# A change to a kernel

A Trainium2 kernel in Tile for eight cores. Each change is traced through the code before it is run; then its result is given, and at the end why.

## The inputs

From the reference program:

~~~python
kernel_name = 'mk_hybrid_d1_jaxref_r4_d764dd'
~~~

The reference program's inputs, by name, type and shape, before any split over the cores:

~~~text
L0_attn_a_x: bfloat16 [2, 2048, 256]
L0_attn_a_W_qkv: bfloat16 [256, 768]
L0_attn_a_b_qkv: bfloat16 [768]
L0_attn_a_ln_w: bfloat16 [256]
L0_attn_a_ln_b: bfloat16 [256]
L0_attn_b_W_q: bfloat16 [256, 256]
L0_attn_b_b_q: bfloat16 [256]
L0_attn_b_W_k: bfloat16 [256, 256]
L0_attn_b_b_k: bfloat16 [256]
L0_attn_b_W_v: bfloat16 [256, 256]
L0_attn_b_b_v: bfloat16 [256]
L0_attn_b_W_o: bfloat16 [256, 256]
L0_attn_b_b_o: bfloat16 [256]
L0_ffn_Wg: bfloat16 [256, 8]
L0_ffn_bg: bfloat16 [8]
L0_ffn_W1: bfloat16 [8, 256, 512]
L0_ffn_b1: bfloat16 [8, 512]
L0_ffn_W2: bfloat16 [8, 512, 256]
L0_ffn_b2: bfloat16 [8, 256]
~~~

## The kernel

This version passes the check below. Lines that stand in the diff are not repeated here, as marked.

~~~python
import ml_dtypes
import numpy as np
import concourse.bass as bass
import concourse.tile as tile
from concourse import mybir
BF = mybir.dt.bfloat16
F32 = mybir.dt.float32
U32 = mybir.dt.uint32
ALU = mybir.AluOpType
ACTF = mybir.ActivationFunctionType
AX = mybir.AxisListType
T = 2048
D = 256
C = 256
E = 8
H = 512
def input_shard_spec():
    return {}
def _tables():
    a = np.arange(128)[:, None]
    b = np.arange(128)[None, :]
    band = ((b >= a - 64) & (b <= a - 1)).astype(np.float32) / 128.0
    tri = np.zeros((128, 128), np.float32)
    tri[:64, :64] = (b >= a)[:64, :64] / 128.0
    ident = np.eye(128, dtype=np.float32)
    blk = (a // 16 == b // 16).astype(np.float32)
    blk17 = np.repeat((a // 16 == np.arange(8)[None, :]).astype(np.float32), 17, axis=1)
# ... lines 28 to 54 stand in the diff
        nc.scalar.preload_act_table_set("gelu_and_others")
# ... lines 56 to 74 stand in the diff
        bva = cp.tile([128, D], BF, name="bva")
        bvb = cp.tile([128, D], BF, name="bvb")
        bob = cp.tile([128, D], BF, name="bob")
        bgb = cp.tile([128, E], BF, name="bgb")
# ... lines 79 to 117 stand in the diff
        blk = shared[:, 384:512]
        blk17 = shared[:, 512:648]
        ones = cp.tile([1, 128], BF, name="ones")
        nc.vector.memset(ones[:], 1.0)
        warm = cp.tile([128, 256], BF, name="warm")
        nc.vector.memset(warm[:], 0.0)
        sBs = [cp.tile([64, 128], BF, name=f"sB{i}") for i in range(2)]
        for sb in sBs:
            nc.gpsimd.memset(sb[:], 0.0)
        mhalf = cp.tile([128, 2], F32, name="mhalf")
        nc.vector.memset(mhalf[:], -0.5)
        bvd = cp.tile([128, 2, D], F32, name="bvd")
        def warm_up(n):
# ... lines 131 to 141 stand in the diff
                pt = ps_m.tile([128, 2, D], BF, name="pt_w", tag="m")
                for k in range(2):
                    for o in range(2):
                        nc.tensor.transpose(
                            pt[:, k, 128 * o : 128 * o + 128], wraw[:, i, o, 128 * k : 128 * k + 128], ident
                        )
                nc.vector.tensor_copy(wT[:, i], pt[:])
                yield
        def evac(eng, dst, src):
            if eng == "act":
                nc.scalar.copy(dst, src)
            else:
                nc.vector.tensor_copy(dst, src)
        def ln_stats(srcs, tag):
            n = len(srcs)
            mv = wp.tile([128, n, 2], F32, name="mv", tag="mv" + tag)
            rs = wp.tile([128, n], F32, name="rs", tag="rs" + tag)
            bs = wp.tile([128, n, 6], F32, name="bs", tag="bs" + tag)
            for i, s in enumerate(srcs):
                nc.vector.bn_stats(bs[:, i], s)
            for i in range(n):
                nc.vector.bn_aggr(mv[:, i], bs[:, i])
            nc.vector.tensor_scalar_add(rs[:], mv[:, :, 1], 1e-5)
            nc.gpsimd.tensor_tensor(rs[:], rs[:], mhalf[:, 0:n], ALU.pow)
            return mv, rs
        def normalize(dst, src, mv, rs, i):
            nc.vector.tensor_scalar(dst, src, mv[:, i, 0:1], rs[:, i : i + 1], ALU.subtract, ALU.mult)
# ... lines 169 to 180 stand in the diff
            xns = []
            for n in range(2):
# ... lines 183 to 200 stand in the diff
                pq = ps_m.tile([128, C], F32, name="pq", tag="m")
                for k in range(2):
                    nc.tensor.matmul(
# ... lines 204 to 213 stand in the diff
                        pk[:], wqkv[:, k, 256 + 128 * j : 384 + 128 * j], xnT[:, k, b, :],
# ... lines 215 to 223 stand in the diff
                m = 128 if n < 2 else 64
                pv = ps_m.tile([128, D], F32, name="pv", tag="m")
                for k in range(2):
                    nc.tensor.matmul(
                        pv[0:m], xnT[:, k, b, 128 * n : 128 * n + m], wqkv[:, k, 512:768],
                        start=(k == 0), stop=(k == 1),
# ... lines 230 to 235 stand in the diff
                for k in range(2):
                    nc.tensor.matmul(
                        sc[:, 0:128], kT[:, k, 128 * n : 128 * n + 128], qT[:, k, 128 * n : 128 * n + 128],
                        start=(k == 0), stop=(k == 1),
                    )
                for k in range(2):
                    nc.tensor.matmul(
# ... lines 243 to 262 stand in the diff
                self.xT = wp.tile([128, 2, C], BF, name="xT")
                self.G = wp.tile([128, 2, 8], F32, name="G")
# ... lines 265 to 271 stand in the diff
                        nc.tensor.matmul(
                            pl[:, n], xT[:, k, 128 * n : 128 * n + 128], wg[:, k], start=(k == 0), stop=(k == 1)
                        )
                lg = wp.tile([128, 2, 8], F32, name="lg")
                nc.vector.tensor_tensor(lg[:], pl[:], bgb[:].unsqueeze(1).broadcast_to([128, 2, 8]), ALU.add)
                top = wp.tile([128, 2, 8], F32, name="top")
                idx = wp.tile([128, 2, 8], U32, name="idx")
                d = wp.tile([128, 2, 8], F32, name="d")
                for n in range(2):
                    nc.vector.max(top[:, n], lg[:, n])
                nc.vector.tensor_tensor(d[:], top[:], top[:, :, 0:1].broadcast_to([128, 2, 8]), ALU.subtract)
                th = wp.tile([128, 2, 8], F32, name="th")
                nc.scalar.activation(th[:], d[:], ACTF.Tanh, scale=0.1)
                for n in range(2):
# ... lines 286 to 291 stand in the diff
                nc.vector.tensor_scalar(ex[:], ex[:], 2.0, -1.0, ALU.mult, ALU.add)
                z = wp.tile([128, 2], F32, name="z")
                nc.vector.reduce_sum(z[:], ex[:], axis=AX.X)
                den = wp.tile([128, 2], F32, name="den")
                nc.vector.scalar_tensor_tensor(den[:], z[:], 1e-9, ex[:, :, 1], ALU.mult, ALU.add)
                nc.vector.tensor_scalar_add(den[:], den[:], 1.0)
# ... lines 298 to 313 stand in the diff
            def bias2(self):
                pg = ps_m.tile([8, 2, 128], BF, name="pg", tag="m")
                for n in range(2):
# ... lines 317 to 326 stand in the diff
                for jp in range(2):
                    ph = ps_h.tile([128, 2, C], F32, name="ph", tag="ph")
                    for j in range(2):
                        hb = 2 * jp + j
                        for k in range(2):
                            nc.tensor.matmul(
                                ph[:, j], w1[:, e, k, 128 * hb : 128 * hb + 128], self.xT[:, k],
                                start=(k == 0), stop=(k == 1),
                            )
                    for j in range(2):
                        hb = 2 * jp + j
# ... lines 338 to 367 stand in the diff
            for g in range(2):
                nc.gpsimd.tensor_copy(vv[:, :, g, 128:129], dec[:, 0:2].unsqueeze(2))
            kf = wp.tile([128, 2, D], BF, name="kf")
            for n in range(2):
                pkv = ps_m.tile([128, 2, D], F32, name="pkv", tag="m")
                for k in range(2):
                    nc.tensor.matmul(
                        pkv[:, 0], xT[:, k, 128 * n : 128 * n + 128], wT[:, 1, k, :], start=(k == 0), stop=False
                    )
                nc.tensor.matmul(pkv[:, 0], ones[:], bkr[:], start=False, stop=True)
                for k in range(2):
# ... lines 379 to 385 stand in the diff
                )
            yield
            pkk = ps_m.tile([128, 2, 129], F32, name="pkk", tag="m")
            for g in range(2):
                for n in range(2):
                    nc.tensor.matmul(
                        pkk[:, g], kf[:, n, 128 * g : 128 * g + 128], vv[:, n, g], start=(n == 0), stop=(n == 1)
                    )
            tm = wp.tile([128, 2, 128], F32, name="tm")
            nc.vector.tensor_tensor(
                tm[:], pkk[:, :, 0:128], blk.unsqueeze(1).broadcast_to([128, 2, 128]), ALU.mult
            )
            nc.vector.tensor_copy(comp[b][:, :, 16:17], pkk[:, :, 128:129])
            nc.vector.reduce_sum(
# ... lines 400 to 405 stand in the diff
                for k in range(2):
# ... lines 407 to 415 stand in the diff
                kv[:].rearrange("p g e -> p (g e)"), kvall[b][:].rearrange("p r f -> p f r"), axis=AX.X
            )
            kvb = wp.tile([128, 2, 136], BF, name="kvb")
            nc.vector.tensor_tensor(
                kvb[:].rearrange("p g (h e) -> p g h e", e=17),
# ... lines 421 to 426 stand in the diff
                for g in range(2):
                    nc.tensor.matmul(
# ... lines 429 to 449 stand in the diff
                for g in range(2):
                    nc.tensor.matmul(
                        po[:], oT[:, g, 128 * n : 128 * n + 128], wT[:, 3, g, :], start=(g == 0), stop=(g == 1)
# ... lines 453 to 516 stand in the diff
~~~

## The check

Each version is built for the chip and then run in the instruction-level simulator with its race detector on. The run must end, and the outputs must be finite and agree with the reference within bounds. A version can fail by a data race, a semaphore race, a deadlock, NaN or inf, wrong values, a read of memory that it has not written, or a refusal by the build. The simulator fills memory that was never written with NaN and refuses most reads of bytes that still belong to an earlier tile. Tile gives a tile its slot at its first write; tiles of one tag take their slots in the order in which the code first writes them, while other ready work may be reordered; a deadlock over slots is found when the kernel is built.

## Change 1, to the kernel above

~~~diff
--- before.py
+++ after.py
@@ -28,27 +28,26 @@
     shared = np.concatenate([ident, band, tri, blk, blk17], axis=1).astype(ml_dtypes.bfloat16)
     first = band.copy()
     first[:64] = 0.0
-    mask0 = np.stack([first] + [band] * 7).astype(ml_dtypes.bfloat16)
+    mask0 = np.stack([first] + [band] * 7)
     n = np.arange(8)[:, None] * C + np.arange(C)[None, :]
     dec = np.exp(-n.astype(np.float64) / T)
     decp = np.ascontiguousarray(dec.reshape(8, 2, 128).transpose(0, 2, 1)).astype(np.float32)
     decp = np.concatenate([decp, (1e-6 / decp.astype(np.float64)).astype(np.float32)], axis=2)
-    iota = np.tile(np.arange(8, dtype=np.float32)[None, :], (128, 1))
-    return shared, mask0, decp, iota
+    iota = np.tile(np.arange(8, dtype=np.float32)[None, None, :], (8, 128, 1))
+    mine = np.concatenate([decp, iota, mask0.astype(np.float32)], axis=2)
+    return shared, np.ascontiguousarray(mine)
 def kernel(tc, ins, outs):
     nc = tc.nc
     x = ins["L0_attn_a_x"]
     out = outs[0]
-    shared_np, mask0_np, decp_np, iota_np = _tables()
+    shared_np, mine_np = _tables()
     shared_d = nc.inline_tensor(shared_np, name="c_shared")
-    mask0_d = nc.inline_tensor(mask0_np, name="c_mask0")
-    decp_d = nc.inline_tensor(decp_np, name="c_dec")
-    iota_d = nc.inline_tensor(iota_np, name="c_iota")
+    mine_d = nc.inline_tensor(mine_np, name="c_mine")
     from contextlib import ExitStack
     with ExitStack() as st:
         cp = st.enter_context(tc.sbuf_pool(name="const", bufs=1))
         wp = st.enter_context(tc.sbuf_pool(name="work", bufs=2))
-        hp = st.enter_context(tc.sbuf_pool(name="hid", bufs=3))
+        hp = st.enter_context(tc.sbuf_pool(name="hid", bufs=9))
         ps_h = st.enter_context(tc.psum_pool(name="psh", bufs=2))
         ps_o = st.enter_context(tc.psum_pool(name="pso", bufs=2))
         ps_m = st.enter_context(tc.psum_pool(name="psm", bufs=4))
@@ -56,19 +55,19 @@
         pid = nc.sync.partition_id()
         row0 = pid * C
         haloff = ((pid + 7) % 8) * C + 192
-        xs = cp.tile([128, 2, 2, D], BF, name="xs")
+        xs = [cp.tile([128, 2, D], BF, name=f"xs{b}") for b in range(2)]
         halo = cp.tile([128, D], BF, name="halo")
         wqkv = cp.tile([128, 2, 768], BF, name="wqkv")
         shared = cp.tile([128, 648], BF, name="shared")
-        mask0 = cp.tile([128, 128], BF, name="mask0")
-        brow = cp.tile([48, 128], BF, name="brow")
-        dec = cp.tile([128, 4], F32, name="dec")
+        mine = cp.tile([128, 140], F32, name="mine")
+        dec, iota, mask0 = mine[:, 0:4], mine[:, 4:12], mine[:, 12:140]
+        browa = cp.tile([6, 128], BF, name="browa")
+        brow = cp.tile([34, 128], BF, name="brow")
         wg = cp.tile([128, 2, E], BF, name="wg")
         w1 = cp.tile([128, E, 2, H], BF, name="w1")
         w2 = cp.tile([128, E, 4, D], BF, name="w2")
         b2 = cp.tile([8, D], BF, name="b2")
         wraw = cp.tile([128, 4, 2, D], BF, name="wraw")
-        iota = cp.tile([128, 8], F32, name="iota")
         bkr = cp.tile([1, D], BF, name="bkr")
         lnw = cp.tile([128, D], BF, name="lnw")
         lnb = cp.tile([128, D], BF, name="lnb")
@@ -79,39 +78,37 @@
         def bcast(name, n, lo=0):
             return ins[name][:].unsqueeze(0)[:, lo : lo + n].broadcast_to([128, n])
         nc.scalar.dma_start(out=shared[:], in_=shared_d[:, :])
+        nc.scalar.dma_start(out=browa[0:6, :], in_=ins["L0_attn_a_b_qkv"].rearrange("(j p) -> j p", p=128))
         nc.scalar.dma_start(out=wqkv[:], in_=ins["L0_attn_a_W_qkv"].rearrange("(k p) n -> p k n", p=128))
-        nc.scalar.dma_start(out=brow[32:38, :], in_=ins["L0_attn_a_b_qkv"].rearrange("(j p) -> j p", p=128))
         nc.scalar.dma_start(out=brow[0:32, :], in_=ins["L0_ffn_b1"].rearrange("e (j p) -> (e j) p", p=128))
-        nc.scalar.dma_start(out=brow[38:40, :], in_=ins["L0_attn_b_b_q"].rearrange("(j p) -> j p", p=128))
-        nc.scalar.dma_start(out=bva[:], in_=bcast("L0_attn_a_b_qkv", D, 512))
-        nc.scalar.dma_start(out=lnw[:], in_=bcast("L0_attn_a_ln_w", D))
-        nc.scalar.dma_start(out=lnb[:], in_=bcast("L0_attn_a_ln_b", D))
+        nc.scalar.dma_start(out=brow[32:34, :], in_=ins["L0_attn_b_b_q"].rearrange("(j p) -> j p", p=128))
+        nc.gpsimd.dma_start(out=bva[:], in_=bcast("L0_attn_a_b_qkv", D, 512))
+        nc.gpsimd.dma_start(out=lnb[:], in_=bcast("L0_attn_a_ln_b", D))
+        nc.gpsimd.dma_start(out=lnw[:], in_=bcast("L0_attn_a_ln_w", D))
         for b in range(2):
             nc.sync.dma_start(
-                out=xs[:, b], in_=x[b, bass.ds(row0, C), :].rearrange("(n p) d -> p n d", p=128)
+                out=xs[b][:], in_=x[b, bass.ds(row0, C), :].rearrange("(n p) d -> p n d", p=128)
             )
             nc.sync.dma_start(out=halo[64 * b : 64 * b + 64, :], in_=x[b, bass.ds(haloff, 64), :])
-        nc.sync.dma_start(out=mask0[:], in_=mask0_d[bass.ds(pid, 1), :, :].rearrange("o p f -> p (o f)"))
-        nc.sync.dma_start(out=dec[:], in_=decp_d[bass.ds(pid, 1), :, :].rearrange("o p f -> p (o f)"))
+        nc.sync.dma_start(out=mine[:], in_=mine_d[bass.ds(pid, 1), :, :].rearrange("o p f -> p (o f)"))
         nc.sync.dma_start(out=wg[:], in_=ins["L0_ffn_Wg"].rearrange("(k p) e -> p k e", p=128))
+        nc.sync.dma_start(out=bgb[:], in_=bcast("L0_ffn_bg", E))
         for e in range(0, E, 2):
             nc.sync.dma_start(
                 out=w1[:, e : e + 2], in_=ins["L0_ffn_W1"][e : e + 2].rearrange("e (k p) h -> p e k h", p=128)
             )
             if e == 0:
-                nc.sync.dma_start(out=bgb[:], in_=bcast("L0_ffn_bg", E))
-                nc.sync.dma_start(out=iota[:], in_=iota_d[:, :])
                 nc.sync.dma_start(out=b2[:], in_=ins["L0_ffn_b2"][:, :])
             nc.sync.dma_start(
                 out=w2[:, e : e + 2], in_=ins["L0_ffn_W2"][e : e + 2].rearrange("e (k p) d -> p e k d", p=128)
             )
+        nc.sync.dma_start(out=bvb[:], in_=bcast("L0_attn_b_b_v", D))
+        nc.sync.dma_start(out=bob[:], in_=bcast("L0_attn_b_b_o", D))
+        nc.sync.dma_start(out=bkr[:], in_=ins["L0_attn_b_b_k"][:].unsqueeze(0))
         for i, nm in enumerate("qkvo"):
             nc.sync.dma_start(
                 out=wraw[:, i], in_=ins["L0_attn_b_W_" + nm].rearrange("(o p) c -> p o c", p=128)
             )
-        nc.sync.dma_start(out=bkr[:], in_=ins["L0_attn_b_b_k"][:].unsqueeze(0))
-        nc.sync.dma_start(out=bvb[:], in_=bcast("L0_attn_b_b_v", D))
-        nc.sync.dma_start(out=bob[:], in_=bcast("L0_attn_b_b_o", D))
         ident = shared[:, 0:128]
         band = shared[:, 128:256]
         tri = shared[0:64, 256:320]
@@ -131,11 +128,12 @@
             pw = ps_h.tile([128, 256], F32, name="pwarm", tag="ph")
             for i in range(n):
                 nc.tensor.matmul(pw[:], warm[:, 0:128], warm[:], start=True, stop=True)
-        bcol = cp.tile([128, 40], F32, name="bcol")
-        def bias_cols():
-            pt = ps_m.tile([128, 40], BF, name="pt_b", tag="m")
-            nc.tensor.transpose(pt[:], brow[0:40, :], ident[0:40, 0:40])
-            nc.vector.tensor_copy(bcol[:], pt[:])
+        bqk = cp.tile([128, 6], F32, name="bqk")
+        bcol = cp.tile([128, 34], F32, name="bcol")
+        def bias_cols(dst, src, n):
+            pt = ps_m.tile([128, n], BF, name="pt_b", tag="m")
+            nc.tensor.transpose(pt[:], src[:], ident[0:n, 0:n])
+            nc.vector.tensor_copy(dst[:], pt[:])
         wT = cp.tile([128, 4, 2, D], BF, name="wT")
         def weight_T():
             for i in range(4):
@@ -169,12 +167,15 @@
         xnT = cp.tile([128, 2, 2, 320], BF, name="xnT")
         def halo_ln():
             mv, rs = ln_stats([halo[:]], "h")
+            yield
             hn = wp.tile([128, D], BF, name="hn")
             normalize(hn[:], halo[:], mv, rs, 0)
+            yield
             pt = ps_m.tile([128, 2, 128], BF, name="pt_h", tag="m")
             for k in range(2):
                 nc.tensor.transpose(pt[:, k], hn[:, 128 * k : 128 * k + 128], ident)
             nc.scalar.copy(xnT[:, :, :, 0:64], pt[:].rearrange("p k (b t) -> p k b t", b=2))
+            yield
         def ln_T(srcs, dst, tag, eng):
             mv, rs = ln_stats(srcs, tag)
             yield
@@ -183,18 +184,23 @@
                 xn = wp.tile([128, D], BF, name="xn", tag=f"xn{n}{tag}")
                 normalize(xn[:], srcs[n], mv, rs, n)
                 xns.append(xn)
+            yield
             pt = ps_m.tile([128, 2, 2, 128], BF, name="pt_x", tag="m")
             for n in range(2):
                 for k in range(2):
                     nc.tensor.transpose(pt[:, k, n], xns[n][:, 128 * k : 128 * k + 128], ident)
-            evac(eng, dst, pt[:].rearrange("p k n t -> p k (n t)"))
+            ptr = pt[:].rearrange("p k n t -> p k (n t)")
+            if eng == "both":
+                nc.vector.tensor_copy(dst[:, 0], ptr[:, 0])
+                nc.scalar.copy(dst[:, 1], ptr[:, 1])
+            else:
+                evac(eng, dst, ptr)
             yield
         x1 = [cp.tile([128, 2, D], F32, name=f"x1_{b}") for b in range(2)]
         def attn_a(b, eng):
-            yield from ln_T([xs[:, b, n] for n in range(2)], xnT[:, :, b, 64:320], "a", eng)
-            xlb = wp.tile([128, 2, D], F32, name="xlb")
-            for n in range(2):
-                nc.gpsimd.tensor_tensor(xlb[:, n], xs[:, b, n], lnb[:], ALU.add)
+            yield from ln_T(
+                [xs[b][:, n] for n in range(2)], xnT[:, :, b, 64:320], "a", "both" if b == 0 else "act"
+            )
             qT = wp.tile([128, 2, C], BF, name="qT")
             kT = wp.tile([128, 2, 320], BF, name="kT")
             for j in range(2):
@@ -204,10 +210,7 @@
                         pq[:], wqkv[:, k, 128 * j : 128 * j + 128], xnT[:, k, b, 64:320],
                         start=(k == 0), stop=(k == 1),
                     )
-                if eng == "act":
-                    nc.scalar.activation(qT[:, j], pq[:], ACTF.Identity, bias=bcol[:, 32 + j : 33 + j])
-                else:
-                    nc.vector.tensor_scalar_add(qT[:, j], pq[:], bcol[:, 32 + j : 33 + j])
+                nc.scalar.activation(qT[:, j], pq[:], ACTF.Identity, bias=bqk[:, j : j + 1])
                 pk = ps_m.tile([128, 320], F32, name="pk", tag="m")
                 for k in range(2):
                     nc.tensor.matmul(
@@ -215,9 +218,9 @@
                         start=(k == 0), stop=(k == 1),
                     )
                 if eng == "act":
-                    nc.scalar.activation(kT[:, j], pk[:], ACTF.Identity, bias=bcol[:, 34 + j : 35 + j])
+                    nc.scalar.activation(kT[:, j], pk[:], ACTF.Identity, bias=bqk[:, 2 + j : 3 + j])
                 else:
-                    nc.vector.tensor_scalar_add(kT[:, j], pk[:], bcol[:, 34 + j : 35 + j])
+                    nc.vector.tensor_scalar_add(kT[:, j], pk[:], bqk[:, 2 + j : 3 + j])
             yield
             v = wp.tile([128, 3, D], BF, name="v")
             for n in range(3):
@@ -230,6 +233,9 @@
                     )
                 nc.vector.tensor_tensor(v[0:m, n], pv[0:m], bva[0:m], ALU.add)
             yield
+            xlb = wp.tile([128, 2, D], F32, name="xlb")
+            for n in range(2):
+                nc.gpsimd.tensor_tensor(xlb[:, n], xs[b][:, n], lnb[:], ALU.add)
             sAs = []
             for n in range(2):
                 sc = ps_m.tile([128, 192], F32, name="sc", tag="m")
@@ -243,20 +249,31 @@
                         sc[0:64, 128:192], kT[:, k, 128 * n + 128 : 128 * n + 192],
                         qT[:, k, 128 * n + 64 : 128 * n + 128], start=(k == 0), stop=(k == 1),
                     )
-                sA = wp.tile([128, 128], BF, name="sA")
+                sA = wp.tile([128, 128], BF, name="sA", tag=f"sA{n}")
                 sAs.append(sA)
-                nc.vector.tensor_tensor(sA[:], sc[:, 0:128], mask0[:] if n == 0 else band, ALU.mult)
+                nc.vector.tensor_tensor(sA[:], sc[:, 0:128], mask0 if n == 0 else band, ALU.mult)
                 nc.vector.tensor_tensor(sBs[n][:, 64:128], sc[0:64, 128:192], tri, ALU.mult)
             yield
+            pos, sts = [], []
             for n in range(2):
                 po = ps_m.tile([128, D], F32, name="po", tag="m")
                 nc.tensor.matmul(po[:], sAs[n][:], v[:, n], start=True, stop=False)
                 nc.tensor.matmul(po[:], sBs[n][:], v[0:64, n + 1], start=False, stop=True)
-                mv, rs = ln_stats([po[:]], f"o{n}")
-                t = wp.tile([128, D], F32, name="t_o")
-                nc.vector.scalar_tensor_tensor(t[:], po[:], mv[:, 0, 0:1], lnw[:], ALU.subtract, ALU.mult)
-                nc.vector.scalar_tensor_tensor(x1[b][:, n], t[:], rs[:, 0:1], xlb[:, n], ALU.mult, ALU.add)
-                yield
+                pos.append(po)
+            yield
+            for n in range(2):
+                sts.append(ln_stats([pos[n][:]], f"o{n}"))
+            ts = []
+            for n in range(2):
+                t = wp.tile([128, D], F32, name="t_o", tag=f"t_o{n}")
+                nc.vector.scalar_tensor_tensor(t[:], pos[n][:], sts[n][0][:, 0, 0:1], lnw[:], ALU.subtract, ALU.mult)
+                ts.append(t)
+            yield
+            for n in range(2):
+                nc.vector.scalar_tensor_tensor(
+                    x1[b][:, n], ts[n][:], sts[n][1][:, 0:1], xlb[:, n], ALU.mult, ALU.add
+                )
+            yield
         class Ffn:
             def __init__(self, src, dst):
                 self.src, self.dst, self.h = src, dst, {}
@@ -265,7 +282,7 @@
                 self.acc = wp.tile([128, 2, D], F32, name="acc")
             def pre(self, eng):
                 xT, G = self.xT, self.G
-                yield from ln_T([self.src[:, n] for n in range(2)], xT[:], "f", eng)
+                yield from ln_T(self.src, xT[:], "f", eng)
                 pl = ps_m.tile([128, 2, 8], F32, name="pl", tag="m")
                 for n in range(2):
                     for k in range(2):
@@ -286,6 +303,7 @@
                     nc.vector.max_index(idx[:, n], top[:, n], lg[:, n])
                 idf = wp.tile([128, 2, 2], F32, name="idf")
                 nc.vector.tensor_copy(idf[:], idx[:, :, 0:2])
+                yield
                 ex = wp.tile([128, 2, 8], F32, name="ex")
                 nc.vector.tensor_scalar(ex[:], th[:], -1.0, 1.0, ALU.mult, ALU.add)
                 nc.vector.reciprocal(ex[:], ex[:])
@@ -298,16 +316,17 @@
                 g = wp.tile([128, 2, 2], F32, name="g")
                 nc.vector.reciprocal(g[:, :, 0], den[:])
                 nc.vector.tensor_tensor(g[:, :, 1], g[:, :, 0], ex[:, :, 1], ALU.mult)
+                yield
                 Gb = wp.tile([128, 2, 8], BF, name="Gb")
-                for n in range(2):
-                    g2 = wp.tile([128, 8], F32, name="g2")
+                g2 = wp.tile([128, 2, 8], F32, name="g2")
+                for n in range(2):
                     nc.vector.tensor_scalar(
-                        G[:, n], iota[:], idf[:, n, 0:1], g[:, n, 0:1], ALU.is_equal, ALU.mult
+                        G[:, n], iota, idf[:, n, 0:1], g[:, n, 0:1], ALU.is_equal, ALU.mult
                     )
                     nc.vector.tensor_scalar(
-                        g2[:], iota[:], idf[:, n, 1:2], g[:, n, 1:2], ALU.is_equal, ALU.mult
-                    )
-                    nc.vector.tensor_tensor(G[:, n], G[:, n], g2[:], ALU.add)
+                        g2[:, n], iota, idf[:, n, 1:2], g[:, n, 1:2], ALU.is_equal, ALU.mult
+                    )
+                nc.vector.tensor_tensor(G[:], G[:], g2[:], ALU.add)
                 nc.gpsimd.tensor_copy(Gb[:], G[:])
                 self.Gb = Gb
                 yield
@@ -317,10 +336,12 @@
                     nc.tensor.transpose(pg[:, n], self.Gb[:, n], ident)
                 gT = wp.tile([8, 2, 128], BF, name="gT")
                 nc.vector.tensor_copy(gT[:], pg[:])
+                yield
                 pb = ps_m.tile([128, 2, D], F32, name="pb", tag="m")
                 for n in range(2):
                     nc.tensor.matmul(pb[:, n], gT[:, n], b2[:], start=True, stop=True)
                 nc.vector.tensor_tensor(self.acc[:], self.acc[:], pb[:], ALU.add)
+                yield
             def layer1(self, e):
                 hT = hp.tile([128, 4, C], BF, name="hT")
                 self.h[e] = hT
@@ -338,30 +359,28 @@
                         nc.scalar.activation(
                             hT[:, hb], ph[:, j], ACTF.Gelu, bias=bcol[:, 4 * e + hb : 4 * e + hb + 1]
                         )
-            def layer2(self, e):
-                hT = self.h.pop(e)
-                for n in range(2):
+            def layer2(self, e, ns=(0, 1)):
+                hT = self.h[e]
+                for n in ns:
                     po = ps_o.tile([128, D], F32, name="po2", tag="o")
                     for hb in range(4):
                         nc.tensor.matmul(
                             po[:], hT[:, hb, 128 * n : 128 * n + 128], w2[:, e, hb],
                             start=(hb == 0), stop=(hb == 3),
                         )
-                    o = self.dst if e == E - 1 else self.acc
-                    a = self.src if e == 0 else self.acc
-                    nc.vector.scalar_tensor_tensor(
-                        o[:, n], po[:], self.G[:, n, e : e + 1], a[:, n], ALU.mult, ALU.add
-                    )
+                    o = self.dst[n] if e == E - 1 else self.acc[:, n]
+                    a = self.src[n] if e == 0 else self.acc[:, n]
+                    nc.vector.scalar_tensor_tensor(o, po[:], self.G[:, n, e : e + 1], a, ALU.mult, ALU.add)
         x2 = [cp.tile([128, 2, D], F32, name=f"x2_{b}") for b in range(2)]
         x3 = [cp.tile([128, 2, D], F32, name=f"x3_{b}") for b in range(2)]
         x2b = [cp.tile([128, 2, D], F32, name=f"x2b_{b}") for b in range(2)]
-        yo = [cp.tile([128, 2, D], BF, name=f"yo_{b}") for b in range(2)]
+        yo = [cp.tile([128, n * D], BF, name=f"yo_{i}") for i, n in enumerate((2, 1, 1))]
+        every = [cp.tile([128, 8, n * D], BF, name=f"every{i}") for i, n in enumerate((2, 1, 1))]
         comp = [cp.tile([128, 2, 17], F32, name=f"comp{b}") for b in range(2)]
         kvall = [cp.tile([128, 8, 34], F32, name=f"kvall{b}") for b in range(2)]
-        every = [cp.tile([128, 8, 2 * D], BF, name=f"every{b}") for b in range(2)]
         def attn_b(b, gather):
             xT = wp.tile([128, 2, C], BF, name="xTb")
-            yield from ln_T([x2[b][:, n] for n in range(2)], xT[:], "b", "dve")
+            yield from ln_T([x2[b][:, n] for n in range(2)], xT[:], "b", "both")
             for n in range(2):
                 nc.gpsimd.tensor_tensor(x2b[b][:, n], x2[b][:, n], bob[:], ALU.add)
             vv = wp.tile([128, 2, 2, 129], BF, name="vv")
@@ -379,7 +398,7 @@
                     nc.tensor.matmul(
                         pkv[:, 1], xT[:, k, 128 * n : 128 * n + 128], wT[:, 2, k, :], start=(k == 0), stop=(k == 1)
                     )
-                nc.vector.tensor_scalar_max(kf[:, n], pkv[:, 0], 0.0)
+                nc.scalar.activation(kf[:, n], pkv[:, 0], ACTF.Relu)
                 nc.vector.scalar_tensor_tensor(
                     vv[:, n, :, 0:128], pkv[:, 1].rearrange("p (g f) -> p g f", g=2), dec[:, n : n + 1],
                     bvd[:, n].rearrange("p (g f) -> p g f", g=2), ALU.mult, ALU.add,
@@ -400,6 +419,7 @@
                 comp[b][:, :, 0:16], tm[:].rearrange("p g (h e) -> p g e h", e=16), axis=AX.X
             )
             gather(b, kvall[b][:], comp[b][:].rearrange("p g e -> p (g e)"))
+            yield
             qf = wp.tile([128, 2, C], BF, name="qf")
             for j in range(2):
                 pq = ps_m.tile([128, C], F32, name="pqb", tag="m")
@@ -407,9 +427,7 @@
                     nc.tensor.matmul(
                         pq[:], wT[:, 0, k, 128 * j : 128 * j + 128], xT[:, k], start=(k == 0), stop=(k == 1)
                     )
-                nc.vector.tensor_scalar(
-                    qf[:, j], pq[:], bcol[:, 38 + j : 39 + j], 0.0, ALU.add, ALU.max
-                )
+                nc.scalar.activation(qf[:, j], pq[:], ACTF.Relu, bias=bcol[:, 32 + j : 33 + j])
             yield
             kv = wp.tile([128, 2, 17], F32, name="kv")
             nc.vector.reduce_sum(
@@ -421,6 +439,7 @@
                 blk17.rearrange("p (h e) -> p h e", e=17).unsqueeze(1).broadcast_to([128, 2, 8, 17]),
                 kv[:].unsqueeze(2).broadcast_to([128, 2, 8, 17]), ALU.mult,
             )
+            yield
             obs = []
             for n in range(2):
                 pn = ps_m.tile([128, 2, 8, 17], F32, name="pn", tag="m")
@@ -429,21 +448,26 @@
                         pn[:, g], qf[:, g, 128 * n : 128 * n + 128],
                         kvb[:, g].rearrange("p (h e) -> p h e", e=17), start=True, stop=True,
                     )
-                rd = wp.tile([128, 2, 8], F32, name="rd")
+                rd = wp.tile([128, 2, 8], F32, name="rd", tag=f"rd{n}")
                 nc.vector.tensor_scalar_add(rd[:], pn[:, :, :, 16], dec[:, 2 + n : 3 + n])
+                obs.append((pn, rd))
+            for n, (pn, rd) in enumerate(obs):
                 nc.vector.reciprocal(rd[:], rd[:])
-                ob = wp.tile([128, 2, 8, 16], BF, name="ob")
+            for n, (pn, rd) in enumerate(obs):
+                ob = wp.tile([128, 2, 8, 16], BF, name="ob", tag=f"ob{n}")
                 nc.vector.tensor_tensor(
                     ob[:], pn[:, :, :, 0:16], rd[:].unsqueeze(3).broadcast_to([128, 2, 8, 16]), ALU.mult
                 )
-                obs.append(ob)
+                obs[n] = ob
             yield
             pt = ps_m.tile([128, 2, 2, 128], BF, name="pt_ob", tag="m")
             for n in range(2):
                 for g in range(2):
                     nc.tensor.transpose(pt[:, g, n], obs[n][:, g].rearrange("p h e -> p (h e)"), ident)
             oT = wp.tile([128, 2, C], BF, name="oT")
-            nc.vector.tensor_copy(oT[:], pt[:].rearrange("p g n t -> p g (n t)"))
+            ptr = pt[:].rearrange("p g n t -> p g (n t)")
+            nc.vector.tensor_copy(oT[:, 0], ptr[:, 0])
+            nc.scalar.copy(oT[:, 1], ptr[:, 1])
             yield
             for n in range(2):
                 po = ps_m.tile([128, D], F32, name="pw", tag="m")
@@ -453,64 +477,115 @@
                     )
                 nc.vector.tensor_tensor(x3[b][:, n], x2b[b][:, n], po[:], ALU.add)
             yield
-        def run(g):
-            for _ in g:
-                pass
-        def chain(*gs):
-            for g in gs:
-                yield from g
-        def weave(ffn, side, per):
-            side = iter(side)
-            k = 0
-            def some():
-                nonlocal k
-                for _ in range(per[k] if k < len(per) else 0):
-                    next(side, None)
-                k += 1
-            ffn.layer1(0)
-            some()
-            for e in range(1, E):
-                ffn.layer1(e)
-                some()
-                ffn.layer2(e - 1)
-                if e == 1:
-                    ffn.bias2()
-                some()
-            ffn.layer2(E - 1)
-            run(side)
+        def pair(t):
+            return [t[:, n] for n in range(2)]
+        def single(fn):
+            fn()
+            yield
+        def bvd_gen():
+            for n in range(2):
+                nc.gpsimd.tensor_scalar(bvd[:, n], bvb[:], dec[:, n : n + 1], None, ALU.mult)
+            yield
+        ET = mybir.EngineType
         with tc.collective(
             replica_groups=[list(range(8))],
-            shared_outs=[kvall[0][:], kvall[1][:], every[0][:], every[1][:]],
-            sems=4,
-        ) as cc:
+            shared_outs=[kvall[0][:], kvall[1][:], every[0][:], every[1][:], every[2][:]],
+            sems=5,
+        ) as cc, tc.manual_schedule(engines={ET.PE, ET.Activation, ET.DVE, ET.Pool}):
             sems = cc.sems
             def gather(i, dst, src):
                 inc = cc.remote_dma_broadcast_einops(dst, src, remote_sem=sems[i], repeat="R p f -> S p R f")
                 cc.wait_inc(sems[i], inc, acquire=[dst])
-            def ship(b):
-                gather(2 + b, every[b][:], yo[b][:].rearrange("p n d -> p (n d)"))
-                nc.sync.dma_start(
-                    out=out[b].rearrange("(r n p) d -> p r n d", r=8, p=128),
-                    in_=every[b][:].rearrange("p r (n d) -> p r n d", n=2),
-                )
+            def ship(i):
+                gather(2 + i, every[i][:], yo[i][:])
+                if i == 0:
+                    nc.sync.dma_start(
+                        out=out[0].rearrange("(r n p) d -> p r n d", r=8, p=128),
+                        in_=every[0][:].rearrange("p r (n d) -> p r n d", n=2),
+                    )
+                else:
+                    nc.sync.dma_start(
+                        out=out[1].rearrange("(r n p) d -> p r n d", r=8, p=128)[:, :, i - 1], in_=every[i][:]
+                    )
+            yo0 = yo[0][:].rearrange("p (n d) -> p n d", n=2)
+            f = [
+                Ffn(pair(x1[0]), pair(x2[0])),
+                Ffn(pair(x1[1]), pair(x2[1])),
+            ]
+            a0, a1, hl = attn_a(0, "dve"), attn_a(1, "act"), halo_ln()
+            p = [f[0].pre("both"), f[1].pre("act")]
+            w, bd = weight_T(), bvd_gen()
+            bb = [attn_b(0, gather), attn_b(1, gather)]
+            def go(*gs):
+                for g in gs:
+                    next(g, None)
             warm_up(24)
-            bias_cols()
-            halo_ln()
-            a0, a1 = attn_a(0, "act"), attn_a(1, "dve")
-            f = [Ffn(x1[0], x2[0]), Ffn(x1[1], x2[1])]
-            run(a0)
-            p0 = f[0].pre("act")
-            next(p0)
-            for _ in range(3):
-                next(a1)
-            run(p0)
-            for n in range(2):
-                nc.gpsimd.tensor_scalar(bvd[:, n], bvb[:], dec[:, n : n + 1], None, ALU.mult)
-            weave(f[0], chain(a1, weight_T(), f[1].pre("dve")), [1] * 16)
-            f2 = Ffn(x3[0], yo[0])
-            weave(f[1], chain(attn_b(0, gather), f2.pre("dve")), [1] * 16)
-            f3 = Ffn(x3[1], yo[1])
-            weave(f2, chain(attn_b(1, gather), f3.pre("dve")), [1] * 16)
-            ship(0)
-            weave(f3, iter(()), [])
+            go(a0, hl, a1)
+            bias_cols(bqk, browa, 6)
+            go(a0, hl, a0, hl, a0, a1)
+            bias_cols(bcol, brow, 34)
+            go(a0, a0, a0, a1, a0, a1, a0)
+            go(p[0], a1, p[0], p[0], p[0])
+            side = {}
+            def at(slot, *gs):
+                side.setdefault(slot, []).extend(gs)
+            B2 = []
+            def new_ffn(fi, i0):
+                b = f[fi].bias2()
+                at(f"B{i0 + 2}", b)
+                at(f"A{i0 + 3}", b)
+            at("A0", p[0], p[0], a1)
+            at("A1", a1)
+            at("B1", a1)
+            at("A2", a1, bd)
+            at("B2", p[1])
+            at("A3", w)
+            at("B3", p[1])
+            at("A4", p[1])
+            at("B4", w)
+            at("A5", w)
+            at("B5", p[1])
+            at("A6", p[1])
+            at("B6", p[1])
+            at("A7", w)
+            new_ffn(0, 0)
+            new_ffn(1, 8)
+            for j in range(2):
+                i0 = 8 * (j + 1)
+                b = bb[j]
+                at(f"B{i0}", b)
+                at(f"A{i0 + 1}", b)
+                at(f"B{i0 + 1}", b)
+                at(f"B{i0 + 2}", b)
+                at(f"B{i0 + 3}", b)
+                at(f"A{i0 + 4}", b)
+                at(f"A{i0 + 5}", b)
+                at(f"B{i0 + 5}", b)
+                at(f"A{i0 + 6}", b)
+                at(f"B{i0 + 6}", b)
+            for i in range(32):
+                fi, e = divmod(i, 8)
+                if e == 0 and fi >= 2:
+                    f.append(Ffn(pair(x3[fi - 2]), pair(yo0) if fi == 2 else [yo[1][:], yo[2][:]]))
+                    pre = f[fi].pre("both")
+                    new_ffn(fi, i)
+                    go(pre, pre)
+                    f[fi - 1].layer2(E - 1)
+                    go(pre)
+                    go(*side.get(f"B{i}", []))
+                    if fi == 3:
+                        ship(0)
+                    f[fi].layer1(0)
+                    go(pre, pre, pre)
+                    continue
+                f[fi].layer1(e)
+                go(*side.get(f"A{i}", []))
+                if i:
+                    fp, ep = divmod(i - 1, 8)
+                    f[fp].layer2(ep, (0,) if fp == 3 else (0, 1))
+                go(*side.get(f"B{i}", []))
+            f[3].layer2(E - 1, (0,))
             ship(1)
+            for e in range(E):
+                f[3].layer2(e, (1,))
+            ship(2)
~~~

### Trace

**1. Diff by hunk.**
- Tables: `mask0`, `dec` and `iota` merge into the f32 `mine` [8,128,140]. `hp` goes from 3 to 9 bufs.
- Const tiles: `xs` becomes a list; `browa` [6,128] and views of `mine` are new, and `brow` goes from [48,128] to [34,128].
- DMAs: reordered, and three broadcasts move to gpsimd.
- Bias columns: `bqk` and `bcol`, loaded by a parameterised `bias_cols`.
- `halo_ln`, `ln_T`: more yields, and a split evacuation "both".
- `attn_a`: `bqk` biases, `xlb` moved, tags `sA{n}` and `t_o{n}`, and two `po` tiles held over a yield.
- `Ffn.pre`: `src` is a list, `g2` is widened, yields are added.
- `bias2`: two yields. `layer2`: an `ns` argument and no `pop`.
- `yo` and `every`: three pieces each. `attn_b`: Relu moves to ScalarE, yields are added, tags `rd{n}` and `ob{n}`, split `oT`.
- Driver: `manual_schedule`, five semaphores, slot tables `side`, and FFN 3 run half by half.

**2. Merged table.** Columns are `decp` 4, `iota` 8, `mask0` 128, total 140. The slices 0:4, 4:12 and 12:140 match. `mask0` as an f32 SBUF operand beside `sc` in PSUM gives one PSUM tensor input, which VectorE allows. One DMA on `mine` writes every byte of all three views.

**3. Bias columns.** `browa` has 6 rows, holding q at 0–1, k at 2–3 and v at 4–5. The reads `bqk[:, j]` and `bqk[:, 2 + j]` match. `brow` rows 0–31 are b1 and 32–33 are b_q. The reads `4 * e + hb` (maximum 31) and `32 + j` match. Both transposes use an identity of n by n. Does either helper run too late? `bias_cols(bqk, browa, 6)` precedes the fourth `a0` step, which holds the first `bqk` read. `bias_cols(bcol, brow, 34)` precedes `layer1(0)`. The order holds.

**4. `attn_a` steps.** There are nine: stats, normalize, transpose, q/k, v, scores, po, stats plus `t`, x1.
- First `go`: a0 step 1, hl 1, a1 1.
- Next: a0 2, hl 2, a0 3, hl 3, a0 4, a1 2. The halo columns of `xnT` are written by hl 3, before a0 4 reads them.
- Next: a0 5, 6, 7, a1 3, a0 8, a1 4, a0 9.
- Then p0 1, a1 5, p0 2 to 4. A0 runs p0 5 and 6 and a1 6; A1, B1 and A2 run a1 7, 8 and 9.

Could a1 overwrite the shared `sBs` before a0 uses it? a0 writes it in step 6 and reads it in step 7. a1 first writes it in slot A0, which is later. That closes.

**5. PSUM tag "m", 4 slots.** After a0 7, two `po` tiles are live. a1 3 then adds one `pt_x`, making three, and evacuates it within its own step. a0 8 is the last reader of both `po` tiles. For a1, the two `po` tiles stay live from A1 to B1, with only a layer1 (tag "ph") and a layer2 (tag "o") between. In `attn_b`, two `pn` tiles live inside one step. No first write waits on a reader issued after it on these paths. Banks are 2 + 2 + 4 = 8.

**6. `pre` and `attn_b` order.** `pre` has six steps: three in `ln_T`, then idf, g, Gb. `xT` is complete after 3 and `G` after 6. For f0, `layer1(0)` follows step 4 and `layer2(0)` at i=1 follows step 6. For f1 the steps are B2, B3, A4, B5, A6, B6, before i=8. `x1[1]` is complete at A2. For f2 and f3: two steps, the previous FFN's `layer2(7)`, one step, `layer1(0)`, three steps. `attn_b` has ten steps and ten slots. For bb[0] these run from B8, after f0's `layer2(7)` wrote `x2[0]`, to B14, before i=16 reads `x3[0]`. `weight_T` gets four slots ending at A7, before B9 or later reads `wT`. These orders hold.

**7. `hT` slots.** `layer1` takes one hT per expert. FFN 3 keeps all eight until the closing loop. Does the eighth find a slot? f2's `layer2(E - 1)` is issued before `f[3].layer1(0)`, so f2's tiles have no later reader. Eight live tiles fit in nine slots. The growth is 6 × 2048 B = 12 KiB; `w1`, `w2` and `every` are 16 KiB each, and the total over all pools stays below about 208 KiB.

**8. FFN 3's halves and `acc`.** The main loop calls:

`f[fp].layer2(ep, (0,) if fp == 3 else (0, 1))`

For fp=3 only n=0 runs. At i=25, `layer2(0, (0,))` computes `o = self.acc[:, 0]` from `src[0]`. So `acc[:, 0]` is written and `acc[:, 1]` is not. At i=26, `layer2(1, (0,))` again touches only `acc[:, 0]`.

Who else touches `acc`? `new_ffn(3, 24)` is called at i=24, since `e == 0 and fi >= 2`. It places `bias2` in B26 and A27. B26 runs the transposes and `gT`. A27, run by `go(*side.get(f"A{i}", []))` before i=27's layer2, resumes after the first yield and issues:

`nc.vector.tensor_tensor(self.acc[:], self.acc[:], pb[:], ALU.add)`

This reads `acc[:]` of shape [128, 2, 256], both halves.

Has any line written f3's `acc[:, 1]` by then? `__init__` only makes the tile. `pre` as printed writes `xT`, `G` and `Gb`. Apart from the output of this add itself, the n=1 half is first written by `f[3].layer2(e, (1,))` with e=0, in the loop after i=31 and after `ship(1)`. Under `manual_schedule`, DVE keeps that order. Even without it, the add is traced before that write, so the write would have to follow the read.

Does f2 avoid this? For it `layer2(0)` at i=17 runs both n, so both halves exist at A19. The same holds for f0 and f1. Only f3 is exposed.

**9. What those bytes hold.** `acc` comes from `wp` with bufs=2, and four Ffn objects use its tag. f3's tile takes f1's slot. Its second half therefore still holds f1's last accumulator, under an earlier tile's ownership. The simulator refuses such a read.

**10. Consequence if the read were tolerated.** The closing `layer2(0, (1,))` takes `a = self.src[1]` because e == 0 and overwrites `acc[:, 1]`. That would drop the b2 term from rows of n=1 of batch 1. This wrong value comes only after the refused read.

**11. Shipping.** `yo` widths 512, 256 and 256 match `every`. Slices `i - 1` are 0 and 1. Semaphore indices 0–1 and 2–4 fit `sems=5`. How the gathers' waits sit with the manual schedule is in no printed line.

**12. Weighing.** The slot, order and shape questions closed. The `acc[:]` read at A27 for FFN 3 is certain on every schedule and precedes the lost bias term. The forecast is a refused read of a half tile whose bytes still belong to the earlier `acc`. Something unseen in the build or the collective could fail sooner, but nothing printed shows it.

Verdict before the run: it reads memory that it has not written, or goes out of bounds (chance of passing: 4 in 100).

### Result

The version read memory that it had not written, or went out of bounds.

~~~text
concourse.bass_interp.WorkerFailure: Worker process crashed during simulation: 1 (exit code 1), 2 (exit code 1), 3 (exit code 1), 4 (exit code 1), 5 (exit code 1), 6 (exit code 1), 7 (exit code 1), 8 (exit code 1)
Worker 1 raised RuntimeError: Attempt to read data for sbuf tensor acc_1513 (id: 219) accessed memory that's potentially conflicting with
- acc_209 (line 282, id: 59)
(The other workers' errors are in this exception's `raised`, and on stderr.)
~~~

## Trying a fix

Steps 8 to 10 found it. `acc_1513` is FFN 3's accumulator and `acc_209` an earlier one in its slot. This repair writes `acc[:, 1]` before A27's bias add and never reseeds it, so expert 0 runs both halves at i=25 and the closing loop starts at 1.

~~~diff
--- before.py
+++ after.py
@@ -583,9 +583,9 @@
                 if i:
                     fp, ep = divmod(i - 1, 8)
-                    f[fp].layer2(ep, (0,) if fp == 3 else (0, 1))
+                    f[fp].layer2(ep, (0,) if fp == 3 and ep > 0 else (0, 1))
                 go(*side.get(f"B{i}", []))
             f[3].layer2(E - 1, (0,))
             ship(1)
-            for e in range(E):
+            for e in range(1, E):
                 f[3].layer2(e, (1,))
             ship(2)
~~~

Both halves of `acc` are now written at i=25, before the bias add at A27, and the closing loop accumulates experts 1 to 7 onto it. Each half still gets every expert once. `G` is complete at i=24, no tile is added, and `hT` still fits nine slots. The first fault may hide one in `ship(1)` or `ship(2)`, but their widths and order agree. Chance of passing: 90 in 100.

The patched version passed the check.

The run confirms that FFN 3's bias add now reads written bytes in both halves and that the outputs agree. It does not show whose slot `acc_1513` took, and the patched version was not run on a chip. The patch cures the fault. It gives up a small part of the change: expert 0's n=1 half runs before `ship(1)`, while experts 1 to 7 stay deferred.

## Why change 1 failed

The deciding rule comes from the check as stated: most reads of bytes that still belong to an earlier tile are refused, and this add's read is one of them. Before the change, `layer2` always ran both halves, and `weave` called `bias2` only after `layer2(0)`, so the whole-tile add found both halves written.

A chip would be harmed too (not run): the add would work on stale numbers, then `layer2(0, (1,))` takes `self.src[n]` at e == 0 and overwrites the half, so those rows lose the `b2` term.

The trace in hindsight. The forecast before the first run was right, by the real cause. Step 8 decided it, and step 9 gave the ownership. That the slot is f1's is the trace's inference from bufs=2; the message does not say which FFN the earlier tile belongs to.

Recounted: nine `attn_a` steps, six `pre` steps, ten `attn_b` steps and ten slots, eight live `hT` in nine slots, 12 KiB of growth. Step 5 has a false detail: between A1 and B1 the loop issues only `layer2`, since the `layer1` of i=1 comes before A1 and the next one after B1. Its conclusion about the slots is unchanged.

Step 10's lost bias term is absent from the patched version, whose closing loop starts at expert 1 and so never takes `self.src[1]` again. Step 11 left the gathers under `manual_schedule` open. The failing run does not settle that; the patched version's pass shows only that the check accepts them.

To carry over. When a loop over tile halves is split so that one half runs much later, list every helper that still reads the whole tile and check that each half is written before that read; check also whether a later write overwrites what the helper added.
